# Token layer: prefix-sum attention plus shared and routed expert feed-forward

A Trainium2 kernel in raw Bass, and a series of changes to it. Each change is traced through the code, then its result is given.

The kernel is raw multi-engine code: each engine runs its own program and only semaphores order them. After normalisation, routing and weight set-up, `body` runs over eight blocks of 512 tokens, computing attention features in rows of `work`, running sums, and the shared feed-forward, whose sum with attention `add_rest` puts into `rest` for SP to store. Expert weights pass through two slots of `experts` and are split into high and low halves in `rounded`, counted by `w_high` and `w_low`. A second phase walks 39 sorted tiles: Pool gathers rows, the tensor engine multiplies by the split weights, and Pool scatters the results to `out`. Several expert-phase buffers are views of block-phase buffers, so the hand-over between the phases rests on counts such as `quot_ready`, `rest_done` and `xT_ps`.

## The inputs

The reference program's inputs, by name, type and shape:

~~~text
L0_attn_x: float32 [2, 2048, 256]
L0_attn_W_in: float32 [768, 256]
L0_attn_W_out: float32 [256, 256]
L0_ffn_ln_w: float32 [256]
L0_ffn_ln_b: float32 [256]
L0_ffn_router_w: float32 [256, 8]
L0_ffn_gate_w: float32 [8, 256, 512]
L0_ffn_up_w: float32 [8, 256, 512]
L0_ffn_down_w: float32 [8, 512, 256]
L0_ffn_sh_gate: float32 [256, 512]
L0_ffn_sh_up: float32 [256, 512]
L0_ffn_sh_down: float32 [512, 256]
~~~

## The kernel

This version passes the check below. Parts that the changes do not touch are left out, as marked.

~~~python
from contextlib import ExitStack
import numpy as np
import concourse.bass as bass
from concourse import mybir
ALU = mybir.AluOpType
ACT = mybir.ActivationFunctionType
AX = mybir.AxisListType.X
F32 = mybir.dt.float32
F32R = mybir.dt.float32r
I32 = mybir.dt.int32
P = 128
B, S, D = 2, 2048, 256
N = B * S
NT = N // P
BLK = 512
TPB = BLK // P
NB = N // BLK
UNIT = BLK // 2
TPU = UNIT // P
NC = D // P
HEADS = 16
DH = D // HEADS
I = 512
NI = I // P
E = 8
LN_EPS = 1e-5
M = 5
R = M * HEADS
HG = DH // NC
ST = NT + E - 1
PAIRS = (ST - 3) // 2
SLOTS = 2
WCOLS = 2 * NC * I + NI * D
# ... lines 34 to 40 left out
BETA = chebyshev_weights()
SCALE = 16.0 / BETA[0]
A2, A3 = 4 * BETA[1] * SCALE, BETA[2] * SCALE
A4, A5 = 64 * BETA[3] * SCALE, 16 * BETA[4] * SCALE
DEN_EPS = 1e-7 * SCALE
CLIP = float(np.float32(1.0 - 1e-6)) * 4.0
# ... lines 47 to 52 left out
CONST, SENT_COLS = layout(
    ("ident", P), ("before", P), ("upto", P), ("ksum", M * R), ("qsum", M * R), ("tileno", E * ST))
SET, CONST_COLS = layout(
# ... lines 56 to 60 left out
    def put(name, value):
        a, b = CONST[name]
        c[:, a:b] = value.reshape(P, -1)
# ... lines 64 to 84 left out
def token_layer_kernel(nc, consts, x, W_in, W_out, ln_w, ln_b, router_w, gate_w, up_w, down_w,
                       sh_gate, sh_up, sh_down, out):
    with ExitStack() as ctx:
        def sb(name, shape, dt=F32):
            return ctx.enter_context(nc.sbuf_tensor(name, shape, dt))
        def bank(name):
            return ctx.enter_context(nc.psum_tensor(name, [P, BLK], F32))
        def sem(name):
            return ctx.enter_context(nc.semaphore(name))
        x_rows = x.rearrange("b s d -> (b s) d")
        out_rows = out.rearrange("b s d -> (b s) d")
        expert_rows = nc.dram_tensor("expert_rows", [N + 1, D], F32, kind="Internal").ap()
        rest_rows = nc.dram_tensor("rest_rows", [N + 1, D], F32, kind="Internal").ap()
        table = nc.dram_tensor("table", [ST * P, 2], I32, kind="Internal").ap()
        def tiles_of(dram):
            return dram[0:N, :].rearrange("(t p) d -> p t d", p=P)
        cst = sb("cst", [P, CONST_COLS])
        def const(name, part=P):
            a, b = CONST[name]
            return cst[0:part, a:b]
# ... lines 105 to 110 left out
        def view(width):
            rounded_at[0] += width
            return rounded[:, rounded_at[0] - width:rounded_at[0]]
# ... lines 114 to 135 left out
        NS = 5
# ... lines 137 to 148 left out
        def flat(ap):
            return ap.rearrange("p a b -> p (a b)")
        def pair(ap):
            return ap.rearrange("p (c n) -> p c n", c=NC)
        W = {name: work[:, n, :] for n, name in enumerate(
            ("kraw", "qraw", "uk", "yk", "sk", "rk", "uq", "yq3", "yq2", "sq", "rq", "uy", "ur", "t1", "t2", "t3"))}
        FS = {name: fsum[:, n, :] for n, name in enumerate(
# ... lines 156 to 165 left out
        raw_out_c = experts[:, 4096:4096 + 2 * D].rearrange("p (r d) -> p r d", r=2)
        grids = experts[:, 4608:4608 + 6 * E * NT].rearrange("p (k n) -> p k n", k=6)
        moments6 = silu[:, 0:NT * 6].rearrange("p (t s) -> p t s", s=6)
        moments = silu[:, NT * 6:NT * 8].rearrange("p (t s) -> p t s", s=2)
        rank, tilemask = (flat(num[:, k]).rearrange("p (e t) -> p e t", t=NT)[:, 0:E, :] for k in range(2))
        small = hid[:, 0, 0:10 * NT].rearrange("p (k t) -> p k t", t=NT)
        zero_row = prod[0:1, :]
        stat = stats[:, :].rearrange("p (t s) -> p t s", s=NS)
        best = hid[:, 1, 0:NT]
        e_rows = [xn[:, k, :] for k in range(2)]
        e_xT = z[:, 0, :]
        e_rest = [work[:, 2 + k, 0:D] for k in range(2)]
        e_silu = work[:, 6, :]
        e_hid = [work[:, 7 + k, :] for k in range(2)]
        e_y = [work[:, 10 + k, 0:D] for k in range(2)]
        PIECES = 3
        PIECE = WCOLS // PIECES
        pK, pV, pQ, pG, pU, pS, pR, pT = [bank(n) for n in ("pK", "pV", "pQ", "pG", "pU", "pS", "pR", "pT")]
        ksum_at, qsum_at = pS[:, 0:TPU * R], pS[:, TPU * R:2 * TPU * R]
        prefix_at, spread_at = pR[:, 0:TPU * R], pR[:, UNIT:2 * UNIT]
        e_gate, e_up = (pK, pG), (pV, pU)
        x_loaded = [sem(f"x_loaded{b}") for b in range(NB)]
        first_loaded, const_loaded, in_loaded, raw_loaded, const_set, zero_set, pads_stored, passed = [
            sem(n) for n in ("first_loaded", "const_loaded", "in_loaded", "raw_loaded", "const_set", "zero_set", "pads_stored",
                             "passed")]
        stat_step, var_ready, root_ready, stats_ready = [sem(n) for n in ("stat_step", "var_ready", "root_ready", "stats_ready")]
        normed_ready, turned, zT_ready, logT_ps, logT_ready, logit_ps, logit_ready = [
            sem(n) for n in ("normed_ready", "turned", "zT_ready", "logT_ps", "logT_ready", "logit_ps", "logit_ready")]
        normed_stored = [sem(f"normed_stored{r}") for r in range(4)]
        gu_hi_ready, gu_lo_ready, out_sorted = sem("gu_hi_ready"), sem("gu_lo_ready"), sem("out_sorted")
        turned_w, whi_ready, wlo_ready, wout_ready = [sem(n) for n in ("turned_w", "whi_ready", "wlo_ready", "wout_ready")]
        route_step, onehot_ready, before_ps, best_ready, score_ready, place_ready, map_ready = [
            sem(n) for n in ("route_step", "onehot_ready", "before_ps", "best_ready", "score_ready", "place_ready", "map_ready")]
# ... lines 199 to 220 left out
        out_stored = [sem(f"out_stored{h}") for h in range(2)]
        eg_ps = sem("eg_ps")
        eu_ps = [sem(f"eu_ps{h}") for h in range(2)]
        xT_ps, xT_kept, xT_hi_ready, xT_lo_ready, esilu_ready, ehid_ready, hT_ps, hT_hi_ready, hT_lo_ready, y_ps, y_ready = [
            sem(n) for n in ("xT_ps", "xT_kept", "xT_hi_ready", "xT_lo_ready", "esilu_ready", "ehid_ready", "hT_ps",
                             "hT_hi_ready", "hT_lo_ready", "y_ps", "y_ready")]
        FIRSTS = 16 * (2 + 2 * NC)
        CONSTS = 16 * 2
        INS = 16 * (3 * NC + 1)
        RAWS = 16 * 3
        GROUPS, GB = 2, 4
        def steady(eng):
            eng.sem_inc(passed, 1)
        def piece(slot, n, part=None):
            if part is None:
                return experts[:, bass.ds(slot * WCOLS + n * PIECE, PIECE)]
            return rounded[:, bass.ds(slot * (2 * WCOLS) + (part * WCOLS + n * PIECE), PIECE)]
        def split_hi(act, slot, n):
            act.activation(piece(slot, n, 0), piece(slot, n), ACT.Copy).then_inc(w_high, 1)
        def split_lo(eng, slot, n):
            eng.tensor_tensor(piece(slot, n, 1), piece(slot, n), piece(slot, n, 0).bitcast(F32), ALU.subtract).then_inc(w_low, 1)
        block = ctx.enter_context(nc.Block())
        @block.sync
        def _(sp):
            for b in range(NB):
                sp.dma_start(x_all[:, TPB * b:TPB * (b + 1), :],
                             tiles_of(x_rows)[:, TPB * b:TPB * (b + 1), :]).then_inc(x_loaded[b], 16)
                if b == 0:
                    sp.dma_start(ident, consts[:, 0:P]).then_inc(first_loaded, 16)
                    sp.dma_start(router[:, :, :], router_w.rearrange("(c p) e -> p c e", p=P)).then_inc(first_loaded, 16)
                    for c in range(NC):
                        sp.dma_start(ln_scale[:, c:c + 1], ln_w[c * P:(c + 1) * P].unsqueeze(1)).then_inc(first_loaded, 16)
                        sp.dma_start(ln_shift[:, c:c + 1], ln_b[c * P:(c + 1) * P].unsqueeze(1)).then_inc(first_loaded, 16)
            w_rows = W_in.rearrange("(s h c g) d -> s c h g d", s=3, c=NC, g=HG)
            for s in range(3):
                for c in range(NC):
                    sp.dma_start(raw_in[:, s, c, :], w_rows[s, c]).then_inc(in_loaded, 16)
            sp.dma_start(raw_out, W_out.rearrange("(r p) d -> p r d", p=P)).then_inc(in_loaded, 16)
            def load_block(into, b, done):
                sp.dma_start(into[:, :, :], tiles_of(x_rows)[:, bass.ds(b * TPB, TPB), :]).then_inc(done, 16)
            load_block(x_next, 0, x_next_in)
            tileno_at = slice(*CONST["tileno"])
            sp.dma_start(cst[:, P:tileno_at.start], consts[:, P:tileno_at.start]).then_inc(const_loaded, 16)
            sp.dma_start(cst[0:1, tileno_at], consts[0:1, tileno_at]).then_inc(const_loaded, 16)
            sp.dma_start(raw_gate.rearrange("p (c n) -> p c n", c=NC), sh_gate.rearrange("(c p) n -> p c n", p=P)).then_inc(raw_loaded, 16)
            sp.dma_start(raw_up.rearrange("p (c n) -> p c n", c=NC), sh_up.rearrange("(c p) n -> p c n", p=P)).then_inc(raw_loaded, 16)
            load_block(x_now, 0, x_now_in)
            sp.dma_start(down_s[:, :, :], sh_down.rearrange("(i p) n -> p i n", p=P)).then_inc(raw_loaded, 16)
            with sp.Fori(0, GROUPS) as g:
                for r in range(GB):
# ... lines 271 to 275 left out
            def load_expert(e):
# ... lines 277 to 279 left out
                sp.dma_start(up.rearrange("p (c n) -> p c n", c=NC), up_w[e].rearrange("(c p) n -> p c n", p=P)).then_inc(w_landed[e], 16)
                sp.dma_start(down.rearrange("p (i n) -> p i n", i=NI), down_w[e].rearrange("(i p) n -> p i n", p=P)).then_inc(w_landed[e], 16)
            def tell_loaded(e):
                sp.wait_ge(w_landed[e], 48)
                sp.sem_inc(w_loaded, 1)
            sp.wait_ge(map_ready, 1)
            sp.wait_ge(turned_w, 4)
            sp.wait_ge(gu_lo_ready, 2)
            for e in range(SLOTS):
                load_expert(e)
            for e in range(SLOTS):
                tell_loaded(e)
            def body(b, first, last):
                if not first:
                    sp.wait_ge(rest_done, 2 * b)
                    sp.dma_start(tiles_of(rest_rows)[:, bass.ds((b - 1) * TPB, TPB), :], rest[:, :, :]).then_inc(rest_stored, 16)
                if not last:
                    sp.wait_ge(base_ready, b + 1)
                    load_block(x_now, b + 1, x_now_in)
                    if not isinstance(b, int) or b < NB - 2:
                        sp.wait_ge(z_ready, b + 2)
                        load_block(x_next, b + 2, x_next_in)
# ... lines 302 to 305 left out
            body(NB - 1, False, True)
            sp.wait_ge(rest_done, 2 * NB)
            sp.dma_start(tiles_of(rest_rows)[:, N // P - TPB:N // P, :], rest[:, :, :]).then_inc(rest_stored, 16)
            for e in range(SLOTS, E):
                sp.wait_ge(w_low, PIECES * (e - SLOTS + 1))
                load_expert(e)
                tell_loaded(e)
            sp.wait_ge(rest_stored, 16 * NB)
        @block.gpsimd
        def _(pool):
            pool.memset(terms[:, :, :, 0:1], 0.0)
            pool.memset(acc[:, :], 0.0)
            pool.memset(stats[:, NB * TPB * NS:], 0.0).then_inc(zero_set, 1)
            entries = sorted_entry[:, :].rearrange("p (t c) -> p t c", c=2)
            pool.memset(entries[:, :, 0:1], N)
            pool.memset(entries[:, :, 1:2], 0)
            pool.memset(prod[:, :], 0.0).then_inc(zero_set, 1)
            pool.iota(entry[:, :].rearrange("p (t c) -> p t c", c=2)[:, :, 0:1], [[P, NT], [0, 1]], base=0,
                      channel_multiplier=1).then_inc(zero_set, 1)
            kb, qb = (const(n).rearrange("p (j m h) -> p j m h", j=TPU, m=M) for n in ("kbias", "qbias"))
            for m in range(M):
# ... lines 327 to 334 left out
            for ap in (const("restart"), const("keep"), flat(tilemask)):
                pool.memset(ap, 1.0).then_inc(const_set, 1)
            pool.wait_ge(const_set, 3)
            for name, every in (("restart", UNIT + 1), ("keep", NB // B)):
                a, z_ = CONST[name]
                for at in range(a, z_, every):
                    pool.memset(cst[:, at:at + 1], 0.0)
            ins = pool.memset(tilemask[:, :, 0:1], 0.0)
            ins.then_inc(const_set, 1)
            pool.wait_ge(zero_set, 3)
            pool.dma_start(table.rearrange("(t p) c -> p t c", p=P), entries).then_inc(pads_stored, 16)
            for rows in (expert_rows, rest_rows):
                for c in range(NC):
                    pool.dma_start(rows[N:N + 1, c * P:(c + 1) * P], zero_row[:, 0:P]).then_inc(pads_stored, 16)
            POOL_STEPS = 4
            def features(u, n0, names, ready, last_ps, done, waits):
# ... lines 351 to 367 left out
                pool.sem_inc(pool_step, 1)
            def k_features(u):
                features(u, 0, ("uk", "yk", "sk", "rk"), kfeat_ready, ksum_ps, kfeat_ready, (uk_ready, rk_ready))
            def q_features(u):
                features(u, 2, ("uq", "yq3", "sq", "rq"), qfeat_ready, qsum_ps, qfeat_ready, (uq_ready, rq_ready))
            def low(b, k, fill, lo, hi, done):
# ... lines 374 to 376 left out
            def low_xn(b):
                for k in range(NC):
                    low(b, k, k, xnT_lo, xnT_hi, xnT_lo_ready)
            def low_xf(b):
                for k in range(NC):
                    low(b, k, NC + k, xfT_lo, xfT_hi, xfT_lo_ready)
            def copy_stats(b, first=False):
                if not first:
                    pool.wait_ge(base_ready, b)
                pool.tensor_copy(stats_now[:, :], stats[:, bass.ds(b * (TPB * NS), 2 * TPB * NS)]).then_inc(now_copied, 1)
            def store_entries(b):
                pool.wait_ge(entries_stored, 16 * TPB * b)
                steady(pool)
                pool.tensor_copy(place_now[:, :], place[:, bass.ds(b * TPB, TPB)])
                pool.tensor_copy(entry_now[:, :], entry[:, bass.ds(b * TPB * 2, TPB * 2)]).then_inc(entry_copied, 1)
                pool.wait_ge(entry_copied, b + 1)
                steady(pool)
                for j in range(TPB):
                    pool.indirect_dma_start(
                        out=table, out_offset=bass.IndirectOffsetOnAxis(ap=place_now[:, j:j + 1], axis=0),
                        in_=entry_now[:, 2 * j:2 * j + 2], in_offset=None).then_inc(entries_stored, 16)
            def body(b, first, last):
                if not first:
                    copy_stats(b)
                k_features(2 * b)
                q_features(2 * b)
                if not last:
                    low_xn(b + 1)
                    k_features(2 * b + 1)
                    q_features(2 * b + 1)
                    store_entries(b)
                    low_xf(b + 1)
            def expert_0_lo(n):
                pool.wait_ge(w_high, n + 1)
                steady(pool)
                split_lo(pool, 0, n)
            pool.wait_ge(stats_ready, GROUPS)
            copy_stats(0, True)
            low_xn(0)
            for n, raw in enumerate((raw_gate, raw_up)):
                pool.wait_ge(gu_hi_ready, n + 1)
                at = slice(n * NC * I, (n + 1) * NC * I)
                pool.tensor_tensor(gu_lo[:, at], raw, gu_hi[:, at].bitcast(F32), ALU.subtract).then_inc(gu_lo_ready, 1)
            low_xf(0)
            for r in range(GB):
                pool.wait_ge(normed_stored[r], 16 * GROUPS)
            pool.wait_ge(pads_stored, 80)
            pool.wait_ge(score_ready, 1)
            pool.wait_ge(place_ready, 1)
            body(0, True, False)
            with pool.Fori(1, NB - 1) as b:
                body(b, False, False)
            body(NB - 1, False, True)
            store_entries(NB - 1)
            expert_0_lo(0)
            k_features(2 * NB - 1)
            q_features(2 * NB - 1)
            pool.wait_ge(entries_stored, 16 * NT)
            pool.dma_start(entries, table.rearrange("(t p) c -> p t c", p=P)).then_inc(entries_back, 16)
            expert_0_lo(1)
            pool.wait_ge(u_ps, NI * NB)
            expert_0_lo(2)
            for r in range(GB):
                pool.wait_ge(normed_stored[r], 16 * GROUPS)
            pool.wait_ge(pT_ps, 4 * NB)
            pool.wait_ge(entries_back, 16)
            def seat(into, set_, t, h):
                pool.tensor_copy(into[:, h:h + 1], sorted_entry[:, bass.ds(2 * t, 1)]).then_inc(set_, 1)
            def gather_row(t, i, h):
                seat(seat_x, seat_x_set, t, h)
                pool.wait_ge(seat_x_set, t + 1)
                steady(pool)
                pool.indirect_dma_start(out=e_rows[h], out_offset=None, in_=expert_rows,
                                        in_offset=bass.IndirectOffsetOnAxis(ap=seat_x[:, h:h + 1], axis=0)).then_inc(row_in[h], 16)
            def gather_rest(t, i, h):
                seat(seat_r, seat_r_set, t, h)
                pool.wait_ge(seat_r_set, t + 1)
                steady(pool)
                pool.indirect_dma_start(out=e_rest[h], out_offset=None, in_=rest_rows,
                                        in_offset=bass.IndirectOffsetOnAxis(ap=seat_r[:, h:h + 1], axis=0)).then_inc(rest_in[h], 16)
            def tile(t, i, h, rows_ahead=True, rest_ahead=True):
                if rows_ahead:
                    pool.wait_ge(xT_ps, t + 2)
                    pool.wait_ge(row_in[1 - h], 16 * (i + h) + 16)
                    steady(pool)
                    gather_row(t + 3, i + 1 + h, 1 - h)
                pool.wait_ge(out_stored[h], 16 * i)
                steady(pool)
                seat(seat_o, seat_o_set, t, h)
                pool.wait_ge(seat_o_set, t + 1)
                pool.wait_ge(y_ready, t + 1)
                steady(pool)
                pool.indirect_dma_start(out=out_rows, out_offset=bass.IndirectOffsetOnAxis(ap=seat_o[:, h:h + 1], axis=0),
                                        in_=e_y[h], in_offset=None, bounds_check=N - 1, oob_is_err=False).then_inc(out_stored[h], 16)
                if rest_ahead:
                    pool.wait_ge(rest_in[h], 16 * i + 16)
                    steady(pool)
                    gather_rest(t + 2, i + 1, h)
            gather_row(0, 0, 0)
            gather_row(1, 0, 1)
            pool.wait_ge(xT_ps, 1)
            pool.wait_ge(row_in[0], 16)
            gather_row(2, 1, 0)
            pool.wait_ge(quot_ready, 2 * NB)
            pool.wait_ge(rest_stored, 16 * NB)
            gather_rest(0, 0, 0)
            gather_rest(1, 0, 1)
            with pool.Fori(0, PAIRS) as i:
                tile(2 * i, i, 0)
                tile(2 * i + 1, i, 1)
            tile(ST - 3, PAIRS, 0, False, True)
            tile(ST - 2, PAIRS, 1, False, False)
            tile(ST - 1, PAIRS + 1, 0, False, False)
            pool.wait_ge(out_stored[0], 16 * (PAIRS + 2))
            pool.wait_ge(out_stored[1], 16 * (PAIRS + 1))
        @block.scalar
        def _(act):
# ... lines 494 to 497 left out
            def affine(out_, ps, c):
                return act.activation(out_, ps, ACT.Identity, scale=ln_scale[:, c:c + 1], bias=ln_shift[:, c:c + 1])
# ... lines 500 to 514 left out
            roots(0)
            act.wait_ge(first_loaded, FIRSTS)
            for b in range(NB):
                if b == 2:
# ... lines 519 to 531 left out
            act.activation(wout[:, :, :], pair(pU[:, :]), ACT.Copy).then_inc(wout_ready, 1)
            act.wait_ge(const_set, 4)
            def normed(b, out_, k, done):
                for j in range(TPB):
# ... lines 536 to 539 left out
            def norm_next(b):
                act.wait_ge(x_next_in, 16 * b + 16)
                act.wait_ge(now_copied, b)
                act.wait_ge(pT_ps, 4 * b)
                steady(act)
                normed(b, xn, 0, xn_ready)
                normed(b, z, 2, z_ready)
            def set_base(b, first):
                act.wait_ge(x_now_in, 16 * b + 16)
                act.wait_ge(now_copied, b + 1)
                if not first:
                    act.wait_ge(rest_done, 2 * b)
                    steady(act)
                for j in range(TPB):
# ... lines 554 to 557 left out
            def keep_xn(b, k):
                act.wait_ge(pT_ps, 4 * b + k + 1)
                if not isinstance(b, int) or b:
                    act.wait_ge(xfT_lo_ready, 2 * b + (k - 1))
# ... lines 562 to 565 left out
            def keep_xf(b, k):
                act.wait_ge(pT_ps, 4 * b + NC + k + 1)
                act.wait_ge(xnT_lo_ready, 2 * b + k + 1)
                act.wait_ge(u_ps, NI * b)
                steady(act)
                affine(xT_raw[:, k, :], pT[:, :], k)
# ... lines 572 to 601 left out
            def gate(b, n):
                act.wait_ge(g_ps, NI * b + n + 1)
                act.wait_ge(hid_ready, NI * b + n)
                steady(act)
                act.activation(silu[:, :], pG[:, :], ACT.Silu).then_inc(silu_ready, 1)
            def body(b, first, last):
                k_squares(2 * b)
                if not first:
                    widen(2 * b - 1)
                q_squares(2 * b)
                if not last:
                    norm_next(b + 1)
                keep_kq(2 * b + 1)
                set_base(b, first)
                if not last:
                    keep_xn(b + 1, 0)
                gate(b, 0)
                if last:
                    act.wait_ge(v_ps, 2 * NB)
                    act.wait_ge(w_loaded, 1)
                    for n in range(PIECES):
                        split_hi(act, 0, n)
                if not last:
                    keep_xn(b + 1, 1)
                k_squares(2 * b + 1)
                gate(b, 1)
                q_squares(2 * b + 1)
                widen(2 * b)
                if not last:
                    keep_kq(2 * b + 2)
                gate(b, 2)
                gate(b, 3)
                if not last:
                    keep_xf(b + 1, 0)
                    keep_xf(b + 1, 1)
# ... lines 637 to 648 left out
            first_block(z, 2, z_ready)
            act.wait_ge(raw_loaded, RAWS)
            for n, raw in enumerate((raw_gate, raw_up)):
                act.activation(gu_hi[:, n * NC * I:(n + 1) * NC * I], raw, ACT.Copy).then_inc(gu_hi_ready, 1)
            keep_xf(0, 0)
            keep_xf(0, 1)
            act.wait_ge(best_ready, 1)
            act.wait_ge(zero_set, 3)
            act.activation(entry[:, :].bitcast(F32).rearrange("p (t c) -> p t c", c=2)[:, :, 1:2], best.unsqueeze(2),
                           ACT.Sigmoid).then_inc(score_ready, 1)
            body(0, True, False)
            with act.Fori(1, NB - 1) as b:
                body(b, False, False)
            body(NB - 1, False, True)
            widen(2 * NB - 1)
            act.wait_ge(u_ps, NI * NB)
            act.wait_ge(w_loaded, 2)
            for n in range(PIECES):
                split_hi(act, 1, n)
            act.wait_ge(entries_back, 16)
            score = sorted_entry[:, :].bitcast(F32)
            def keep_xT(t, i, h):
                act.wait_ge(xT_ps, t + 1)
                act.wait_ge(xT_lo_ready, t)
                steady(act)
                for c in range(NC):
                    ins = affine(e_xT[:, c * P:(c + 1) * P], pT[:, c * P:(c + 1) * P], c)
                ins.then_inc(xT_kept, 1)
                act.wait_ge(xT_kept, t + 1)
                act.wait_ge(eu_ps[h], i)
                steady(act)
                act.activation(e_xT_hi[h], e_xT, ACT.Copy).then_inc(xT_hi_ready, 1)
            def expert_gate(t, h):
                act.wait_ge(eg_ps, t + 1)
                act.wait_ge(ehid_ready, t)
                act.activation(e_silu, e_gate[h][:, :], ACT.Silu, scale=score[:, bass.ds(2 * t + 1, 1)]).then_inc(esilu_ready, 1)
# ... lines 685 to 689 left out
            def tile(t, i, h, ahead=True):
                e = act.value_load(tile_split[0:1, bass.ds(t, 1)], min_val=0, max_val=E - 1)
                slot = e % SLOTS
                with act.If(e > 0):
                    act.wait_ge(w_loaded, e + 1)
                    act.wait_ge(eu_ps[1 - h], i + h)
                    steady(act)
                    split_hi(act, slot, 0)
                keep_hT(t - 1)
                expert_gate(t, h)
                if ahead:
                    keep_xT(t + 1, i + h, 1 - h)
                with act.If(e > 0):
                    split_hi(act, slot, 1)
                    act.wait_ge(y_ps, t)
                    steady(act)
                    split_hi(act, slot, 2)
            keep_xT(0, 0, 0)
            act.wait_ge(quot_ready, 2 * NB)
            expert_gate(0, 0)
            keep_xT(1, 0, 1)
            with act.Fori(0, PAIRS) as i:
                tile(2 * i + 1, i, 1)
                tile(2 * i + 2, i + 1, 0)
            tile(ST - 2, PAIRS, 1)
            tile(ST - 1, PAIRS + 1, 0, False)
            keep_hT(ST - 1)
        @block.vector
        def _(dve):
# ... lines 719 to 723 left out
            for g in range(GROUPS):
# ... lines 725 to 758 left out
                dve.tensor_scalar(stat[:, at, 4], stat[:, at, 0], 1.0, None, ALU.add).then_inc(stats_ready, 1)
            dve.wait_ge(in_loaded, INS)
            for r in range(2):
                ins = dve.tensor_copy(raw_out_c[:, r, :].rearrange("p (c h g) -> p c h g", c=NC, g=HG),
# ... lines 763 to 769 left out
            def by_tile(ap):
                return ap.rearrange("p e t -> p t e")
# ... lines 772 to 780 left out
            dve.wait_ge(logit_ready, NB)
            dve.wait_ge(const_loaded, CONSTS)
            dve.wait_ge(const_set, 4)
            dve.tensor_reduce(best, by_tile(logit[:, :, :]), AX, ALU.max).then_inc(best_ready, 1)
            dve.wait_ge(best_ready, 1)
# ... lines 786 to 808 left out
            DEN_STEPS = 5
# ... lines 810 to 817 left out
            def denominator(u, b, keep):
                dve.wait_ge(qsum_ps, u + 1)
                dve.tensor_tensor(qsb[:, :], qsum_at, const("qbias"), ALU.add).then_inc(qsb_ready, 1)
                dve.wait_ge(prefix_ps, u + 1)
                dve.tensor_tensor(acc[:, 0:R], acc[:, R:2 * R], ksb[:, R:2 * R], ALU.add).then_inc(den_step, 1)
                dve.wait_ge(qsb_ready, u + 1)
                dve.tensor_tensor(prod[:, :], qsb[:, :], prefix_at, ALU.mult).then_inc(den_step, 1)
                dve.wait_ge(den_step, DEN_STEPS * u + 3)
                if keep:
                    dve.tensor_scalar(acc[:, 0:R], acc[:, 0:R], KEEP(b), None, ALU.mult).then_inc(acc_kept, 1)
                dve.wait_ge(recip_ready, u)
                dve.tensor_reduce(den[:, :], prod[:, :].rearrange("p (j m h) -> p j h m", j=TPU, m=M), AX,
                                  ALU.add).then_inc(den_step, 1)
                dve.wait_ge(den_step, DEN_STEPS * u + 4)
                dve.tensor_scalar(den[:, :], den[:, :], DEN_EPS, None, ALU.add).then_inc(den_step, 1)
                dve.wait_ge(den_step, DEN_STEPS * u + 5)
                dve.wait_ge(wide_ready, u)
                dve.reciprocal(recip[:, :], den[:, :]).then_inc(recip_ready, 1)
            def quotient(u, a):
                dve.wait_ge(spread_ps, u + 1)
                dve.tensor_tensor(num[:, a], num[:, a], spread_at.unsqueeze(1).to_broadcast([P, NC, UNIT]),
                                  ALU.mult).then_inc(quot_ready, 1)
            def KEEP(b):
                at = CONST["keep"][0] + 1
                return cst[:, bass.ds(b + at, 1)]
# ... lines 843 to 847 left out
            def add_rest(b):
                dve.wait_ge(base_ready, b + 1)
                dve.wait_ge(rest_stored, 16 * b)
                for k, ps in enumerate((pG, pU)):
                    dve.wait_ge(out_ps, 2 * b + k + 1)
                    dve.tensor_tensor(flat(rest[:, 2 * k:2 * k + 2, :]), flat(base[:, 2 * k:2 * k + 2, :]), ps[:, :],
                                      ALU.add).then_inc(rest_done, 1)
            count = [0]
            UNIT_STEPS = 19
            def unit(b, a, first):
                u = 2 * b + a
                count[0] = 0
                def step(ins):
                    ins.then_inc(dve_step, 1)
                    count[0] += 1
                    return count[0]
                def need(k):
                    dve.wait_ge(dve_step, UNIT_STEPS * u + k)
                def term(m):
                    return terms[:, m, :, 1:UNIT + 1]
                def sum_(m):
                    return run[:, m, :, 1:UNIT + 1]
                def running(m):
                    return step(dve.tensor_tensor_scan(flat(run[:, m]), const("restart"), flat(terms[:, m]), 0.0, ALU.mult, ALU.add))
# ... lines 872 to 943 left out
                assert count[0] == UNIT_STEPS, count[0]
            dve.wait_ge(zero_set, 3)
            dve.wait_ge(pads_stored, 80)
            for r in range(GB):
                dve.wait_ge(normed_stored[r], 16 * GROUPS)
# ... lines 949 to 960 left out
            route_op(dve.tensor_tensor(follower, follower, begins, ALU.mult))
            route_op(dve.tensor_scalar(begins, follower, float(E), None, ALU.is_lt))
            dve.tensor_tensor(tile_split[:, :], follower, begins, ALU.mult).then_inc(map_ready, 1)
            unit(0, 1, True)
            with dve.Fori(1, NB) as b:
                unit(b, 0, False)
                unit(b, 1, False)
            denominator(2 * NB - 1, NB - 1, True)
            quotient(2 * NB - 1, 1)
            dve.wait_ge(w_low, PIECES)
            dve.wait_ge(w_high, 2 * PIECES)
            for n in range(PIECES):
                split_lo(dve, 1, n)
            add_rest(NB - 1)
            score = sorted_entry[:, :].bitcast(F32)
            dve.wait_ge(entries_back, 16)
            def expert_hidden(t, i, h):
                dve.wait_ge(esilu_ready, t + 1)
                dve.wait_ge(eu_ps[h], i + 1)
                if not isinstance(t, int) or t > 1:
                    dve.wait_ge(hT_ps, t - 1)
                dve.scalar_tensor_tensor(e_hid[h], e_up[h][:, :], score[:, bass.ds(2 * t + 1, 1)], e_silu,
                                         ALU.mult, ALU.mult).then_inc(ehid_ready, 1)
# ... lines 984 to 988 left out
            def low_xT(t, h):
                dve.wait_ge(xT_hi_ready, t + 1)
                dve.tensor_tensor(e_xT_lo[h], e_xT, e_xT_hi[h].bitcast(F32), ALU.subtract).then_inc(xT_lo_ready, 1)
            def low_hT(t):
                dve.wait_ge(hT_hi_ready, t + 1)
                dve.tensor_tensor(e_hT_lo, pQ[:, :], e_hT_hi.bitcast(F32), ALU.subtract).then_inc(hT_lo_ready, 1)
            def tile(t, i, h, ahead=True):
                e = dve.value_load(tile_split[0:1, bass.ds(t, 1)], min_val=0, max_val=E - 1)
                slot = e % SLOTS
                with dve.If(e > 0):
                    dve.wait_ge(w_high, e * PIECES + 1)
                    split_lo(dve, slot, 0)
                low_hT(t - 1)
                expert_hidden(t, i, h)
                if ahead:
                    low_xT(t + 1, 1 - h)
                expert_out(t - 1, i - 1 + h, 1 - h)
                with dve.If(e > 0):
                    for n in range(1, PIECES):
                        dve.wait_ge(w_high, e * PIECES + (n + 1))
                        split_lo(dve, slot, n)
            low_xT(0, 0)
            low_xT(1, 1)
            expert_hidden(0, 0, 0)
            with dve.Fori(0, PAIRS) as i:
                tile(2 * i + 1, i, 1)
                tile(2 * i + 2, i + 1, 0)
            tile(ST - 2, PAIRS, 1)
            tile(ST - 1, PAIRS + 1, 0, False)
            low_hT(ST - 1)
            expert_out(ST - 1, PAIRS + 1, 0)
        @block.tensor
        def _(pe):
            pe.wait_ge(first_loaded, FIRSTS)
            def turn(b, g, r):
                pe.wait_ge(normed_ready, b + 1)
# ... lines 1025 to 1061 left out
            turn_logits(NB - 1)
            pe.wait_ge(in_loaded, INS)
            pe.wait_ge(zT_ready, NB)
            for s, ps in enumerate((pK, pV, pQ)):
# ... lines 1066 to 1074 left out
            pe.wait_ge(onehot_ready, 1)
            pe.wait_ge(const_loaded, CONSTS)
            pe.wait_ge(const_set, 4)
            pe.matmul(pS[:, 0:E * NT], const("before"), grids[:, 2, :], start=True, stop=True)
            pe.matmul(pR[:, 0:E * NT], const("ones"), grids[:, 2, :], start=True, stop=True).then_inc(before_ps, 1)
# ... lines 1080 to 1087 left out
            def turn_block(b, k, src, ready, fill):
                pe.wait_ge(ready, b + 1)
                pe.wait_ge(pT_used, 4 * b + fill)
                for j in range(TPB):
                    ins = pe.transpose(pT[:, j * P:(j + 1) * P], src[:, j, k * P:(k + 1) * P], ident)
                ins.then_inc(pT_ps, 1)
            def turn_xn(b, k):
                turn_block(b, k, xn, xn_ready, k)
            def turn_z(b, k):
                turn_block(b, k, z, z_ready, NC + k)
# ... lines 1098 to 1109 left out
            def gate_up(b, n):
                if n == 0:
                    pe.wait_ge(xfT_lo_ready, 2 * b + 2)
                    pe.wait_ge(rest_done, 2 * b)
                for ps, part, free, done in ((pG, 0, silu_ready, g_ps), (pU, 1, hid_ready, u_ps)):
                    pe.wait_ge(free, NI * b + n)
                    terms_ = []
                    for k in range(NC):
# ... lines 1118 to 1131 left out
            def prefix(u):
                pe.wait_ge(ksb_ready, u + 1)
                pe.wait_ge(quot_ready, u)
                pe.matmul(prefix_at, const("upto"), ksb[:, :], start=True, stop=False)
                pe.matmul(prefix_at, const("ones"), acc[:, :], start=False, stop=True).then_inc(prefix_ps, 1)
            def spread(u):
                pe.wait_ge(wide_ready, u + 1)
                for j in range(TPU):
                    ins = pe.transpose(spread_at[:, j * P:(j + 1) * P], flat(recip_wide[:, j * HEADS:(j + 1) * HEADS, :]), ident)
                ins.then_inc(spread_ps, 1)
            def down_shared(b, k):
                pe.wait_ge(hid_ready, NI * b + NI)
                for j in range(TPU):
                    at = (TPU * k + j) * P
                    for n in range(NI):
                        pe.matmul((pG, pU)[k][:, j * D:(j + 1) * D], hid[:, n, at:at + P], down_s[:, n, :],
                                  start=(j == 0 and n == 0), stop=False, skip_group_check=True)
            def project_out(b):
                pe.wait_ge(quot_ready, 2 * b + 2)
                for k, ps in enumerate((pG, pU)):
                    for j in range(TPU):
                        for c in range(NC):
                            ins = pe.matmul(ps[:, j * D:(j + 1) * D], num[:, k, c, j * P:(j + 1) * P], wout[:, c, :],
                                            start=False, stop=(c == NC - 1), skip_group_check=True)
                    ins.then_inc(out_ps, 1)
            def body(b, first, last):
                if not first:
                    spread(2 * b - 1)
                    down_shared(b - 1, 1)
                project(b, 1)
                if not first:
                    project_out(b - 1)
                head_sums(2 * b, 0)
                if not last:
                    turn_xn(b + 1, 0)
                gate_up(b, 0)
                if not last:
                    turn_xn(b + 1, 1)
                prefix(2 * b)
                head_sums(2 * b, 1)
                gate_up(b, 1)
                if not last:
                    project(b + 1, 0)
                spread(2 * b)
                gate_up(b, 2)
                gate_up(b, 3)
                if not last:
                    turn_z(b + 1, 0)
                head_sums(2 * b + 1, 0)
                if not last:
                    turn_z(b + 1, 1)
                prefix(2 * b + 1)
                head_sums(2 * b + 1, 1)
                down_shared(b, 0)
# ... lines 1186 to 1190 left out
            turn_z(0, 1)
            pe.wait_ge(wout_ready, 1)
            pe.wait_ge(gu_lo_ready, 2)
            body(0, True, False)
            with pe.Fori(1, NB - 1) as b:
                body(b, False, False)
            body(NB - 1, False, True)
            spread(2 * NB - 1)
            down_shared(NB - 1, 1)
            def turn_rows(t, i, h):
                pe.wait_ge(row_in[h], 16 * i + 16)
                pe.wait_ge(xT_kept, t)
                for c in range(NC):
                    ins = pe.transpose(pT[:, c * P:(c + 1) * P], e_rows[h][:, c * P:(c + 1) * P], ident)
                ins.then_inc(xT_ps, 1)
            def split_product(ps, lhs_hi, lhs_lo, at, width, parts):
                passes = [(lhs, part, k) for lhs, part in ((lhs_hi, 0), (lhs_hi, 1), (lhs_lo, 0)) for k in range(parts)]
                for n, (lhs, part, k) in enumerate(passes):
                    ins = pe.matmul(ps, lhs[:, k * P:(k + 1) * P], rounded[:, bass.ds(at + (part * WCOLS + k * width), width)],
                                    start=(n == 0), stop=(n == len(passes) - 1))
                return ins
            def up_or_gate(t, h, part, at):
                ps, done = ((e_gate[h], eg_ps), (e_up[h], eu_ps[h]))[part]
                split_product(ps[:, :], e_xT_hi[h], e_xT_lo[h], at + part * PIECE, I, NC).then_inc(done, 1)
# ... lines 1215 to 1220 left out
            def down(t, at):
                pe.wait_ge(hT_lo_ready, t + 1)
                pe.wait_ge(y_ready, t)
                split_product(pS[:, 0:D], e_hT_hi, e_hT_lo, at + 2 * PIECE, D, NI).then_inc(y_ps, 1)
            def step(t, i, h, ahead=True, behind=True):
                experts_now = pe.value_load(tile_expert[0:1, bass.ds(t, 1)], min_val=0, max_val=E ** 3 - 1)
                def column(e):
                    return (e % SLOTS) * (2 * WCOLS)
                if ahead:
                    turn_rows(t + 1, i + h, 1 - h)
                up_or_gate(t, h, 1, column(experts_now // E))
                if behind:
                    down(t - 1, column(experts_now))
                turn_hidden(t, h)
                if ahead:
                    e = experts_now // E ** 2
                    pe.wait_ge(w_low, e * PIECES + PIECES)
                    steady(pe)
                    pe.wait_ge(xT_lo_ready, t + 2)
                    up_or_gate(t + 1, 1 - h, 0, column(e))
            turn_rows(0, 0, 0)
            project_out(NB - 1)
            pe.wait_ge(map_ready, 1)
            pe.wait_ge(w_low, PIECES)
            pe.wait_ge(xT_lo_ready, 1)
            up_or_gate(0, 0, 0, 0)
            pe.wait_ge(rest_done, 2 * NB)
            step(0, 0, 0, behind=False)
            with pe.Fori(0, PAIRS) as i:
                step(2 * i + 1, i, 1)
                step(2 * i + 2, i + 1, 0)
            step(ST - 2, PAIRS, 1)
            step(ST - 1, PAIRS + 1, 0, ahead=False)
            down(ST - 1, pe.value_load(tile_expert[0:1, ST - 1:ST], min_val=0, max_val=E ** 2 - 1) // E % SLOTS * (2 * WCOLS))
_INS = ["L0_attn_x", "L0_attn_W_in", "L0_attn_W_out", "L0_ffn_ln_w", "L0_ffn_ln_b", "L0_ffn_router_w", "L0_ffn_gate_w",
        "L0_ffn_up_w", "L0_ffn_down_w", "L0_ffn_sh_gate", "L0_ffn_sh_up", "L0_ffn_sh_down"]
def kernel(**inputs):
# ... lines 1258 to 1265 left out
    for name, a in arrays.items():
        args.append(nc.dram_tensor(name, a.shape, _mybir.dt.from_np(a.dtype), kind="ExternalInput").ap())
    out = nc.dram_tensor("out", (B, S, D), _mybir.dt.float32, kind="ExternalOutput").ap()
# ... lines 1269 to 1272 left out
~~~

## The check

Each version is built for the chip and then run in the instruction-level simulator with its race detector on. The run must end, and the outputs must be finite and agree with the reference within bounds. A version can fail by a data race (a PSUM bank conflict among them), a semaphore race, a deadlock, NaN or inf, wrong values, a read of memory that it has not written, or a refusal by the build. The simulator fills memory that was never written with NaN and refuses most reads of bytes that still belong to an earlier tile.

## Change 1, to the kernel above

~~~diff
--- before.py
+++ after.py
@@ -172,9 +172,9 @@
         zero_row = prod[0:1, :]
         stat = stats[:, :].rearrange("p (t s) -> p t s", s=NS)
         best = hid[:, 1, 0:NT]
-        e_rows = [xn[:, k, :] for k in range(2)]
-        e_xT = z[:, 0, :]
+        e_rows = [work[:, k, 0:D] for k in range(2)]
         e_rest = [work[:, 2 + k, 0:D] for k in range(2)]
+        e_xT = work[:, 4, 0:D]
         e_silu = work[:, 6, :]
         e_hid = [work[:, 7 + k, :] for k in range(2)]
         e_y = [work[:, 10 + k, 0:D] for k in range(2)]
@@ -402,14 +402,18 @@
                 q_features(2 * b)
                 if not last:
                     low_xn(b + 1)
-                    k_features(2 * b + 1)
-                    q_features(2 * b + 1)
-                    store_entries(b)
+                k_features(2 * b + 1)
+                q_features(2 * b + 1)
+                store_entries(b)
+                if not last:
                     low_xf(b + 1)
-            def expert_0_lo(n):
-                pool.wait_ge(w_high, n + 1)
-                steady(pool)
-                split_lo(pool, 0, n)
+                else:
+                    for n in range(PIECES):
+                        pool.wait_ge(w_high, n + 1)
+                        if n == PIECES - 1:
+                            pool.wait_ge(u_ps, NI * NB)
+                        steady(pool)
+                        split_lo(pool, 0, n)
             pool.wait_ge(stats_ready, GROUPS)
             copy_stats(0, True)
             low_xn(0)
@@ -427,18 +431,11 @@
             with pool.Fori(1, NB - 1) as b:
                 body(b, False, False)
             body(NB - 1, False, True)
-            store_entries(NB - 1)
-            expert_0_lo(0)
-            k_features(2 * NB - 1)
-            q_features(2 * NB - 1)
             pool.wait_ge(entries_stored, 16 * NT)
             pool.dma_start(entries, table.rearrange("(t p) c -> p t c", p=P)).then_inc(entries_back, 16)
-            expert_0_lo(1)
-            pool.wait_ge(u_ps, NI * NB)
-            expert_0_lo(2)
             for r in range(GB):
                 pool.wait_ge(normed_stored[r], 16 * GROUPS)
-            pool.wait_ge(pT_ps, 4 * NB)
+            pool.wait_ge(quot_ready, 2 * NB)
             pool.wait_ge(entries_back, 16)
             def seat(into, set_, t, h):
                 pool.tensor_copy(into[:, h:h + 1], sorted_entry[:, bass.ds(2 * t, 1)]).then_inc(set_, 1)
@@ -474,13 +471,12 @@
                     gather_rest(t + 2, i + 1, h)
             gather_row(0, 0, 0)
             gather_row(1, 0, 1)
+            pool.wait_ge(rest_stored, 16 * NB)
+            gather_rest(0, 0, 0)
+            gather_rest(1, 0, 1)
             pool.wait_ge(xT_ps, 1)
             pool.wait_ge(row_in[0], 16)
             gather_row(2, 1, 0)
-            pool.wait_ge(quot_ready, 2 * NB)
-            pool.wait_ge(rest_stored, 16 * NB)
-            gather_rest(0, 0, 0)
-            gather_rest(1, 0, 1)
             with pool.Fori(0, PAIRS) as i:
                 tile(2 * i, i, 0)
                 tile(2 * i + 1, i, 1)
@@ -705,7 +701,6 @@
                     steady(act)
                     split_hi(act, slot, 2)
             keep_xT(0, 0, 0)
-            act.wait_ge(quot_ready, 2 * NB)
             expert_gate(0, 0)
             keep_xT(1, 0, 1)
             with act.Fori(0, PAIRS) as i:
@@ -967,10 +962,6 @@
                 unit(b, 1, False)
             denominator(2 * NB - 1, NB - 1, True)
             quotient(2 * NB - 1, 1)
-            dve.wait_ge(w_low, PIECES)
-            dve.wait_ge(w_high, 2 * PIECES)
-            for n in range(PIECES):
-                split_lo(dve, 1, n)
             add_rest(NB - 1)
             score = sorted_entry[:, :].bitcast(F32)
             dve.wait_ge(entries_back, 16)
@@ -1008,6 +999,10 @@
                         dve.wait_ge(w_high, e * PIECES + (n + 1))
                         split_lo(dve, slot, n)
             low_xT(0, 0)
+            dve.wait_ge(w_low, PIECES)
+            dve.wait_ge(w_high, 2 * PIECES)
+            for n in range(PIECES):
+                split_lo(dve, 1, n)
             low_xT(1, 1)
             expert_hidden(0, 0, 0)
             with dve.Fori(0, PAIRS) as i:
@@ -1197,6 +1192,9 @@
             body(NB - 1, False, True)
             spread(2 * NB - 1)
             down_shared(NB - 1, 1)
+            project_out(NB - 1)
+            pe.wait_ge(map_ready, 1)
+            pe.wait_ge(rest_done, 2 * NB)
             def turn_rows(t, i, h):
                 pe.wait_ge(row_in[h], 16 * i + 16)
                 pe.wait_ge(xT_kept, t)
@@ -1239,12 +1237,9 @@
                     pe.wait_ge(xT_lo_ready, t + 2)
                     up_or_gate(t + 1, 1 - h, 0, column(e))
             turn_rows(0, 0, 0)
-            project_out(NB - 1)
-            pe.wait_ge(map_ready, 1)
             pe.wait_ge(w_low, PIECES)
             pe.wait_ge(xT_lo_ready, 1)
             up_or_gate(0, 0, 0, 0)
-            pe.wait_ge(rest_done, 2 * NB)
             step(0, 0, 0, behind=False)
             with pe.Fori(0, PAIRS) as i:
                 step(2 * i + 1, i, 1)
~~~

This change puts `e_rows` and `e_xT` in `work`, drops the scalar engine's `quot_ready` wait, and reorders the expert-0 and expert-1 `split_lo` calls, the first gathers and `project_out(NB - 1)`. Two things are to be checked: whether every last-unit access to the reused `work` rows is ordered before `gather_row`, `keep_xT` and `expert_gate` write them, and whether the reordered waits on `w_low`, `rest_done` and `rest_stored` can all be met.

`gather_row` fills rows 0 and 1 of `work` only past `pool.wait_ge(quot_ready, 2 * NB)`, a count of 16. The sixteenth increment is `quotient(2 * NB - 1, 1)`, behind every `unit` call; the Trainium skill ("PSUM — Partial Sum Buffer") gives strict FIFO queues and matmuls completing in program order. That `quotient` waits for `spread(2 * NB - 1)`, after the tensor engine's last `body`, which waits for `wide_ready` 16; `widen(2 * NB - 1)` follows the scalar engine's squares. Pool's `q_features(2 * b + 1)` precedes the `entry_copied` wait in `store_entries(b)`. `keep_xT` needs `xT_ps`, which follows `row_in[0]`, and `expert_gate` needs `eg_ps`, later still. Rows 4 and 6 are covered too.

`w_low` 3 comes from Pool's `split_lo` calls, which need `w_high` 1 to 3 and `u_ps` 32, all block-phase work. `project_out(NB - 1)` needs `quot_ready` 16 and brings `out_ps` to 16; `add_rest(NB - 1)` then brings `rest_done` to 16, and SP's eighth store brings `rest_stored` to 128. None of these needs `turn_rows`, so every wait is met.

Verdict: it passes the check.

Result: the version passed the check.

## Change 2, to the kernel above

~~~diff
--- before.py
+++ after.py
@@ -1197,6 +1197,9 @@
             body(NB - 1, False, True)
             spread(2 * NB - 1)
             down_shared(NB - 1, 1)
+            project_out(NB - 1)
+            pe.wait_ge(map_ready, 1)
+            pe.wait_ge(rest_done, 2 * NB)
             def turn_rows(t, i, h):
                 pe.wait_ge(row_in[h], 16 * i + 16)
                 pe.wait_ge(xT_kept, t)
~~~

This change adds `project_out(NB - 1)` and waits on `map_ready` and `rest_done` before the tensor engine's `turn_rows(0, 0, 0)`, keeping the later call and waits. Two things are to be checked: whether `rest_done` can reach `2 * NB` without anything that `turn_rows(0, 0, 0)` releases, and whether no result depends on `pG`, `pU` or `out_ps` as the second `project_out(NB - 1)` leaves them.

On the vector engine `add_rest(NB - 1)` stands behind `quotient(2 * NB - 1, 1)`, `w_low` 3, `w_high` 6 and three `split_lo` calls. Pool runs `expert_0_lo(0)` to `expert_0_lo(2)` before its first `gather_row`, and the scalar engine's six `split_hi` calls precede `keep_xT(0, 0, 0)`. `add_rest` then needs `rest_stored` 112, SP's seven earlier stores, and `out_ps` 15 and 16, which the added `project_out(NB - 1)` supplies once `quot_ready` is 16. Its two adds bring `rest_done` to 16. Nothing here waits for `xT_ps`, so the tensor engine passes.

The second `project_out(NB - 1)` uses `start=False`: it adds the same products onto `pG` and `pU` again and takes `out_ps` to 18. `rest_done` 16 has already shown both banks read, and `add_rest` never waits for `out_ps` above 16. The banks next serve as `e_gate[1]` and `e_up[1]`, where `split_product` opens with `start=(n == 0)` over all 512 columns and overwrites them. Their readers wait for `eg_ps` 2 and `eu_ps[1]` 1, raised after that. The doubled sums reach no result.

Verdict: it passes the check.

Result: the version passed the check.

## Change 3, on top of change 1

~~~diff
--- before.py
+++ after.py
@@ -661,6 +661,7 @@
             act.wait_ge(w_loaded, 2)
             for n in range(PIECES):
                 split_hi(act, 1, n)
+            act.wait_ge(quot_ready, 2 * NB)
             act.wait_ge(entries_back, 16)
             score = sorted_entry[:, :].bitcast(F32)
             def keep_xT(t, i, h):
~~~

This change makes the scalar engine wait for `quot_ready` to reach `2 * NB` after splitting slot 1 and before its `entries_back` wait. Two things are to be checked: whether the vector engine can finish `quotient(2 * NB - 1, 1)` without any scalar-engine work placed after the new wait, and whether all earlier accesses to the `work` rows under `e_xT` and `e_silu` are ordered before `keep_xT` and `expert_gate` write them.

The new wait follows `widen(2 * NB - 1)`, the `u_ps` wait for 32, `w_loaded` 2 and three `split_hi` calls. `quotient(2 * NB - 1, 1)` waits for `spread_ps` 16 from `spread(2 * NB - 1)`, which waits for `wide_ready` 16; the sixteenth `widen` is already ahead of the new wait. `denominator(2 * NB - 1, NB - 1, True)` needs `qsum_ps` and `prefix_ps` 16 from the tensor engine's last `body`. The scalar work behind the wait, from `keep_xT` on, serves expert tiles only, so 16 is reached.

`e_xT` is row 4 of `work` and `e_silu` row 6. At `quot_ready` 16 the vector engine's FIFO has finished every `unit`, `spread(2 * NB - 1)` has followed the matmuls of the tensor engine's last `body`, and the scalar engine's squares precede its `widen`. Pool's `q_features(2 * b + 1)` precedes the `entry_copied` wait in `store_entries(b)`, passed before `gather_row(0, 0, 0)`. `keep_xT` needs `xT_ps` 1, raised by `turn_rows` after that gather raises `row_in[0]`; `expert_gate` needs `eg_ps` 1, later on the tensor engine. Both writes come after every earlier access.

Verdict: it passes the check.

Result: the version passed the check.
